# Pacing of the per-group row gathers on the GpSimd queue, with a running count of rows landed per slot

A Trainium2 kernel in raw Bass, reviewed for correctness before it was run.

## The reference

~~~python
import numpy as np
import jax
import jax.numpy as jnp
def _softmax(x, axis=-1):
    return jax.nn.softmax(x, axis=axis)
def _gelu(x):
    return jax.nn.gelu(x, approximate=True)
def _silu(x):
    return jax.nn.silu(x)
def _sigmoid(x):
    return jax.nn.sigmoid(x)
def _layernorm(x, axis=-1, eps=1e-05):
    m = jnp.mean(x, axis=axis, keepdims=True)
    v = jnp.var(x, axis=axis, keepdims=True)
    return (x - m) / jnp.sqrt(v + eps)
def _scatter_add(tgt, idx, src, axis=0):
    return tgt.at[idx].add(src)
def _segment_sum(src, seg, n):
    return jax.ops.segment_sum(src, seg, n)
kernel_name = 'mk_gnn_resnorm_d1_gnn_r8_304728'
def setup_inputs(seed: int=0):
    np.random.seed(seed)
    _w = jnp.asarray
    def _rec_inputs():
        import jax
        import jax.numpy as jnp
        _gk = jax.random.key(seed)
        x = -0.000202 + 1 * jax.random.normal(jax.random.fold_in(_gk, 1), (12500, 64), jnp.float32)
        src = jax.random.randint(jax.random.fold_in(_gk, 2), (400000,), 0, 12500, jnp.int32)
        dst = jax.random.randint(jax.random.fold_in(_gk, 3), (400000,), 0, 12500, jnp.int32)
        _o = jnp.argsort(dst, stable=True)
        src = src[_o]
        dst = dst[_o]
        edge_attr_16 = 0.000196303 + 1.00016 * jax.random.normal(jax.random.fold_in(_gk, 11), (400000, 16), jnp.float32)
        return (x, src, dst, edge_attr_16)
    x, src, dst, edge_attr_16 = _rec_inputs()
    def _L0_gnn_setup():
        import jax, jax.numpy as jnp
        import numpy as np
        N_NODES = 12500
        N_EDGES = 200000
        HIDDEN = 64
        EDGE_DIM = 16
        key = jax.random.key(seed)
        ks = jax.random.split(key, 9)
        x = jax.random.normal(ks[0], (N_NODES, HIDDEN), dtype=jnp.float32)
        edge_index = jax.random.randint(ks[1], (2, N_EDGES), 0, N_NODES, dtype=jnp.int32)
        edge_attr = jax.random.normal(ks[2], (N_EDGES, EDGE_DIM), dtype=jnp.float32)
        s1 = 1.0 / np.sqrt(HIDDEN * 2 + EDGE_DIM)
        s2 = 1.0 / np.sqrt(HIDDEN)
        s3 = 1.0 / np.sqrt(HIDDEN * 2)
        W1 = jax.random.uniform(ks[3], (HIDDEN * 2 + EDGE_DIM, HIDDEN), jnp.float32, -s1, s1)
        b1 = jax.random.uniform(ks[4], (HIDDEN,), jnp.float32, -s1, s1)
        W2 = jax.random.uniform(ks[5], (HIDDEN, HIDDEN), jnp.float32, -s2, s2)
        b2 = jax.random.uniform(ks[6], (HIDDEN,), jnp.float32, -s2, s2)
        W3 = jax.random.uniform(ks[7], (HIDDEN * 2, HIDDEN), jnp.float32, -s3, s3)
        b3 = jax.random.uniform(ks[8], (HIDDEN,), jnp.float32, -s3, s3)
        return {'x': x, 'edge_index': edge_index, 'edge_attr': edge_attr, 'W1': W1, 'b1': b1, 'W2': W2, 'b2': b2, 'W3': W3, 'b3': b3}
    _L0_gnn_all = _L0_gnn_setup()
    _L0_gnn_in = {k: v for k, v in _L0_gnn_all.items() if k in ('W1', 'b1', 'W2', 'b2', 'W3', 'b3')}
    del _L0_gnn_all
    return {'x': x, 'src': src, 'dst': dst, 'edge_attr_16': edge_attr_16, 'L0_gnn_W1': _L0_gnn_in['W1'], 'L0_gnn_b1': _L0_gnn_in['b1'], 'L0_gnn_W2': _L0_gnn_in['W2'], 'L0_gnn_b2': _L0_gnn_in['b2'], 'L0_gnn_W3': _L0_gnn_in['W3'], 'L0_gnn_b3': _L0_gnn_in['b3']}
def reference(x, src, dst, edge_attr_16, L0_gnn_W1, L0_gnn_b1, L0_gnn_W2, L0_gnn_b2, L0_gnn_W3, L0_gnn_b3):
    import jax
    import jax.numpy as jnp
    def _L0_gnn_ref(x, edge_index, edge_attr, W1, b1, W2, b2, W3, b3):
        import jax, jax.numpy as jnp
        import numpy as np
        N_NODES = 12500
        N_EDGES = 200000
        HIDDEN = 64
        EDGE_DIM = 16
        src, dst = (edge_index[0], edge_index[1])
        m_in = jnp.concatenate([x[src], x[dst], edge_attr], axis=-1)
        h = jax.nn.silu(m_in @ W1 + b1)
        messages = jax.nn.silu(h @ W2 + b2)
        agg = jax.ops.segment_sum(messages, dst, num_segments=x.shape[0])
        node_in = jnp.concatenate([x, agg], axis=-1)
        return jax.nn.silu(node_in @ W3 + b3)
    edge_index = jnp.stack([src, dst])
    x = _layernorm(x + _L0_gnn_ref(x, edge_index, edge_attr_16, L0_gnn_W1, L0_gnn_b1, L0_gnn_W2, L0_gnn_b2, L0_gnn_W3, L0_gnn_b3), axis=-1)
    return x
_drawn_inputs = setup_inputs
def setup_inputs(seed=0):
    import zlib
    import numpy as np
    out = dict(_drawn_inputs(seed))
    spreads = {}
    factors = {}
    for name, (base, spread) in spreads.items():
        noise = np.random.default_rng([zlib.crc32(name.encode()), seed]).standard_normal(out[name].shape)
        drawn = base * np.exp(spread * noise) if base else spread * noise
        out[name] = jnp.asarray(drawn.astype(out[name].dtype))
    for name, factor in factors.items():
        out[name] = (out[name] * factor).astype(out[name].dtype)
    return out
~~~

## The kernel before

This version passed the check below.

Parts that the change does not touch are left out, as marked.

~~~python
import concourse.bass as bass
import concourse.mybir as mybir
from contextlib import ExitStack
def gnn_layer(nc, x, src, dst, edge_attr, W1, b1, W2, b2, W3, b3, out):
    F32, I32, F32R = mybir.dt.float32, mybir.dt.int32, mybir.dt.float32r
    ALU, ACT, AX = mybir.AluOpType, mybir.ActivationFunctionType, mybir.AxisListType
    P = 128
    N, H = x.shape
    E, D = edge_attr.shape
    T = 8
    HT = T // 2
    G = P * T
    FULL = E // G
    TT = (E - FULL * G) // P
    assert 0 < TT < T and E == FULL * G + TT * P and 2 * H == P and T * D == P
    NG = FULL + 1
    WIN = P - H - D
    LASTW = N - WIN
    IOTA = slice(WIN, 2 * WIN)
    OH, XS, EA = slice(0, WIN), slice(WIN, WIN + H), slice(WIN + H, P)
    NT = -(-N // P)
    NPAD = NT * P
    N0 = (NT - 1) * P
    NREM = N - N0
    EPS = 1e-5
    C = HT * P
    B = 24
    BODIES = FULL // B
    S = 12
    CH = 8
    RING = 3
    NW = 6
    LEAD = 3
    CHUNKS = FULL // CH
    assert B % S == 0 and B == CH * RING and B % NW == 0 and FULL - CHUNKS * CH < CH - 1 and FULL > BODIES * B
    LT = B * G * N // (E * P)
    LN = LT * P
    PER_GROUP = LN // B
    LOTS = BODIES - 1
    LAST_T = NT - LOTS * LT
    SETTLED = 4
    LOT_READ, LOT_SUM, LOT_ZC, LOT_SILU, LOT_MEAN, LOT_SQ, LOT_STD, LOT_NORM, LOT_STORE = 8, 9, 10, 11, 12, 13, 14, 15, 17
    assert LN % B == 0 and LAST_T == T and LT < T and SETTLED <= LOT_READ
    QF = FULL // P
    QR = FULL - QF * P
    Q = QF + 1
    PER_BODY = 12
    PICKED = T - 1
    PARTS = 2
    HB = C // H
    ROUNDS = 2
    PLACES = ROUNDS * HB
    SETS = -(-NT // PLACES)
    PLACE_MASK = P * (PLACES - 1)
    PIECES = [(r, c) for r in range(ROUNDS) for c in range(SETS) if c * PLACES + r * HB < NT]
    NP = len(PIECES)
    assert P * PLACES * (1 << (SETS - 1).bit_length()) > NPAD and PER_BODY % 2 == 0
    AFTER_SUMS, AFTER_SECOND, AFTER_FIRST = range(3)
    SPOTS = 3 * B
    def spot(piece):
        return piece * SPOTS // (PER_BODY * NP)
    KEY_MASK = sum(P * PLACES << i for i in range((SETS - 1).bit_length())) + P - 1
    BEGUN = [spot(i * NP) for i in range(PER_BODY)]
    HALF = [spot(i * NP + sum(r == 0 for r, _ in PIECES) - 1) for i in range(PER_BODY)]
    ENDED = [spot(i * NP + NP - 1) for i in range(PER_BODY)]
    KEYED = [min(h + 1, e) for h, e in zip(HALF, ENDED)]
    TARGET = [e // 3 + 3 for e in ENDED]
    assert len(set(t % B for t in TARGET)) == PER_BODY and max(TARGET) < B + S
    FIRST_PICK, BODY_OF = min(TARGET), {t % B: i for i, t in enumerate(TARGET)}
    def picked(g):
        i = BODY_OF.get(g % B)
        return i is not None and 0 <= (g - TARGET[i]) // B < BODIES
    def tiles_of(g):
        return TT if g == FULL else T - picked(g)
    def rows_landed(k, v):
        def upto(g):
            return sum(tiles_of(h) for h in range(g % S, g + 1, S))
        if isinstance(k, int):
            return 16 * upto(k * B + v)
        each = upto(2 * B + v) - upto(B + v)
        assert all(upto(q * B + v) == upto(B + v) + (q - 1) * each for q in range(1, BODIES) if q * B + v < FULL)
        return k * (16 * each) + 16 * (upto(B + v) - each)
    ctx = ExitStack()
    with ctx:
        def sb(name, shape, dt=F32):
            return ctx.enter_context(nc.sbuf_tensor(name, shape, dt))
        def pb(name, banks=()):
            return ctx.enter_context(nc.psum_tensor(name, [P, *banks, C], F32))
        def sem(name):
            return ctx.enter_context(nc.semaphore(name))
        node_d = nc.dram_tensor("node_terms", [NPAD, 2 * H], F32, kind="Internal").ap()
        sums = sb("sums", [P, NPAD])
        parts = sb("parts", [P, PARTS, NT, H], F32R)
        edge_in = sb("edge_in", [P, S, T, P])
        src_i = sb("src_i", [P, RING, CH, T], I32)
        dst_i = sb("dst_i", [P, RING, CH, T], I32)
        ea = sb("ea", [P, RING, CH, T * D])
# ... lines 98 to 181 left out
        s_win = [sem(f"window_loaded{w}") for w in range(NW)]
        s_xg = [sem(f"x_gathered{s}") for s in range(S)]
        s_eac = sem("ea_placed")
        s_rel = sem("dst_rel_made")
# ... lines 186 to 233 left out
        ANY = 2
        SRC, DST = 0, 1
        REST = CHUNKS * CH
# ... lines 237 to 249 left out
        BANKS = [(k, min(k + HT, NT)) for k in range(0, NT, HT)]
# ... lines 251 to 253 left out
        def row(w):
            return w.rearrange("(a n) -> a n", a=1)
        def column(w):
            return w.rearrange("(n a) -> n a", a=1)
        msg_all = msg[:, :, :, :].rearrange("p c a f -> p (c a f)")
        def done(k, v):
            return k * B + (v + 1)
        def ring(v):
            return v // CH % RING, v % CH
        def loaded(k, v):
            return k * 16 + 16 * (v // B + 1)
        @block.sync
        def _(sp):
            def load_chunk(c, q):
                sp.dma_start(src_i[:, q, :, :], src_c[c]).then_inc(s_src[q], 16)
                sp.dma_start(dst_i[:, q, :, :], dst_c[c]).then_inc(s_dst[q], 16)
                sp.dma_start(ea[:, q, :, :], ea_c[c]).then_inc(s_ea[q], 16)
            def load_rest(q):
                many = FULL - REST
                sp.dma_start(src_i[:, q, 0:many, :], src_r).then_inc(s_src[q], 16)
                sp.dma_start(dst_i[:, q, 0:many, :], dst_r).then_inc(s_dst[q], 16)
                sp.dma_start(ea[:, q, 0:many, :], ea_r).then_inc(s_ea[q], 16)
                sp.dma_start(src_i[:, q, many, 0:TT], src_t).then_inc(s_tail, 16)
                sp.dma_start(dst_i[:, q, many, 0:TT], dst_t).then_inc(s_tail_dst, 16)
                sp.dma_start(dst_i[:, q, many, TT:T], no_node[:, TT:T]).then_inc(s_tail_dst, 16)
                sp.dma_start(ea[:, q, many, 0:TT * D], ea_t).then_inc(s_tail_ea, 16)
            sp.dma_start(src_i[:, 0, :, :], src_c[0]).then_inc(s_src[0], 16)
            sp.dma_start(dst_g[:, 0:QF, :],
                         dst[0:QF * P * G].rearrange("(q p e) -> p q e", p=P, e=G)).then_inc(s_dst_g, 16)
# ... lines 283 to 291 left out
            sp.dma_start(xs[0:NREM, NT - 1, :], x[N0:N, :]).then_inc(s_x, 16)
            sp.dma_start(src_i[:, 1, :, :], src_c[1]).then_inc(s_src[1], 16)
            sp.dma_start(dst_i[:, 0, :, :], dst_c[0]).then_inc(s_dst[0], 16)
            sp.dma_start(ea[:, 0, :, :], ea_c[0]).then_inc(s_ea[0], 16)
# ... lines 296 to 313 left out
            def store_lot(n, b):
                sp.wait_ge(lots.norm, n + 1)
                sp.dma_start(out[bass.ds(b * LN, LN), :].rearrange("(k p) f -> p k f", p=P), y[:, 0:LT, :]).then_inc(lots.out, 16)
            def body(k, with_lot=True, last=False):
                for u in range(B):
                    if with_lot and u == 0:
                        load_lot(k - 1, k - 1)
                    sp.wait_ge(s_z1, done(k, u))
                    load_window(k * B + (u + NW), u % NW)
                    if u % CH == CH - 1:
                        if not last:
                            load_chunk(k * RING + (RING + u // CH), u // CH)
                        elif u < CH:
                            load_rest(u // CH)
                    if with_lot and u == LOT_STORE:
                        store_lot(k - 1, k - 1)
            def redo(first):
                with sp.Fori(0, LOTS) as b:
                    load_lot(b + first, b)
                    store_lot(b + first, b)
                sp.wait_ge(lots.out, 16 * (first + LOTS + 1))
            for n in range(2):
                sp.wait_ge(s_noded[n], 16 * len(BANKS[n::2]))
            with sp.If(general == 0):
                for g in range(NW):
                    load_window(g, g)
                body(0, with_lot=False)
                with sp.Fori(1, BODIES - 1) as k:
                    body(k)
                body(BODIES - 1, last=True)
                for g in range(BODIES * B + NW, NG):
                    sp.wait_ge(s_z1, g - NW + 1)
                    load_window(g, g % NW)
                sp.wait_ge(lots.out, 16 * (LOTS + 1))
                with sp.If(late == 1):
                    sp.wait_ge(s_sums, 1)
                    redo(LOTS)
            with sp.Else():
                for q in range(RING):
                    sp.wait_ge(s_src[q], 16)
                    sp.wait_ge(s_dst[q], 16)
                    sp.wait_ge(s_ea[q], 16)
                sp.wait_ge(a_clear, 1)
                def load_any(g):
                    sp.dma_start(src_i[:, 0, 0, :], src_v[g]).then_inc(a_load, 16)
                    sp.dma_start(dst_i[:, 0, 0, :], dst_v[g]).then_inc(a_load, 16)
                    sp.dma_start(ea[:, 0, 0, :], ea_v[g]).then_inc(a_load, 16)
                load_any(0)
                with sp.Fori(1, FULL) as g:
                    sp.wait_ge(a_added, g * NT)
                    sp.nop(nofuse=True)
                    load_any(g)
                sp.wait_ge(a_added, FULL * NT)
                sp.dma_start(src_i[:, 0, 0, 0:TT], src_t).then_inc(a_load, 16)
                sp.dma_start(dst_i[:, 0, 0, 0:TT], dst_t).then_inc(a_load, 16)
                sp.dma_start(ea[:, 0, 0, 0:TT * D], ea_t).then_inc(a_load, 16)
                sp.wait_ge(s_sums, 1)
                redo(0)
            first = LOTS * LT
            sp.dma_start(y[:, 0:LAST_T - 1, :], x[first * P:N0, :].rearrange("(k p) f -> p k f", p=P)).then_inc(final.x, 16)
            sp.dma_start(y[0:NREM, LAST_T - 1, :], x[N0:N, :]).then_inc(final.x, 16)
            sp.dma_start(term[:, :, :], node_v[:, first:NT, H:2 * H]).then_inc(final.term, 16)
            sp.wait_ge(final.norm, 1)
            sp.dma_start(out[first * P:N0, :].rearrange("(k p) f -> p k f", p=P), y[:, 0:LAST_T - 1, :]).then_inc(final.out, 16)
            sp.dma_start(out[N0:N, :], y[0:NREM, LAST_T - 1, :]).then_inc(final.out, 16)
            sp.wait_ge(final.out, 32)
        @block.gpsimd
        def _(pool):
            nc.gpsimd.memset(ident[:], 0.0).then_inc(s_ident, 1)
            pool.wait_ge(s_ident, 1)
            nc.gpsimd.affine_select(out=ident[:], in_=ident[:], compare_op=ALU.not_equal, fill=1.0, base=0,
                                    pattern=[[-1, P]], channel_multiplier=1).then_inc(s_ident, 1)
            nc.gpsimd.iota(iota[:], pattern=[[1, P]], base=0, channel_multiplier=0,
                           allow_small_or_imprecise_dtypes=True).then_inc(s_const, 1)
            nc.gpsimd.iota(early[:], pattern=[[P * PER_GROUP, Q]], base=-PER_GROUP * SETTLED, channel_multiplier=PER_GROUP,
                           allow_small_or_imprecise_dtypes=True).then_inc(s_const, 1)
            nc.gpsimd.iota(key_of[:], pattern=[[P * PLACES, SETS]], base=0, channel_multiplier=1,
                           allow_small_or_imprecise_dtypes=True).then_inc(s_const, 1)
            nc.gpsimd.iota(place_of[:], pattern=[[P, PLACES]], base=0, channel_multiplier=0,
                           allow_small_or_imprecise_dtypes=True).then_inc(s_const, 1)
            def gather(indices, to_slot, tiles, arrived):
                for t in range(tiles):
                    pool.indirect_dma_start(
                        out=edge_in[:, to_slot, t, XS], out_offset=None, in_=x[:, :],
                        in_offset=bass.IndirectOffsetOnAxis(ap=indices[:, t:t + 1], axis=0),
                    ).then_inc(arrived, 16)
            def fill(k, v, tiles):
                q, column_of = ring(v)
                if column_of == 0:
                    pool.wait_ge(s_src[q], loaded(k, v))
                    pool.nop(nofuse=True)
                gather(src_i[:, q, column_of, :], v % S, tiles, s_xg[v % S])
            for g in range(S):
                fill(0, g, tiles_of(g))
            pool.wait_ge(s_flag, 1)
            general = pool.value_load(flags_i[0:1, 0:1], min_val=0, max_val=1)
            with pool.If(general == 0):
                def refill(k, v, tiles):
                    pool.wait_ge(s_in_T, done(k, v - S))
                    pool.nop(nofuse=True)
                    fill(k, v, tiles)
                turns = (FULL - S) // B
                with pool.Fori(0, turns) as k:
                    for v in range(S, S + B):
                        refill(k, v, T - ((v % B) in BODY_OF))
                for g in range(S + turns * B, FULL):
                    refill(0, g, tiles_of(g))
                pool.wait_ge(s_in_T, FULL - S + 1)
                pool.wait_ge(s_tail, 16)
                gather(src_i[:, ring(FULL)[0], FULL % CH, :], FULL % S, TT, s_xg[FULL % S])
            with pool.Else():
                def gather_both(tiles):
                    gather(src_i[:, 0, 0, :], SRC, tiles, a_gath[SRC])
                    gather(dst_i[:, 0, 0, :], DST, tiles, a_gath[DST])
                with pool.Fori(0, FULL) as g:
                    pool.wait_ge(a_load, g * 48 + 48)
                    pool.nop(nofuse=True)
                    gather_both(T)
                pool.wait_ge(a_load, FULL * 48 + 48)
                gather_both(TT)
        @block.scalar
        def _(act):
            act.wait_ge(s_zeroed, 2)
            loads = [(w_in[XS, w, :], W1[0:H, :]) for w in range(NW)]
            loads += [(w_in[EA, w, :], W1[2 * H:2 * H + D, :]) for w in range(NW)]
            loads += [(w_dst[XS, :], W1[H:2 * H, :])]
            for a in range(2):
                half = slice(a * H, a * H + H)
                loads += [(w_node[half, a, 0, :], W1[H:2 * H, :]), (w_node[half, a, 1, :], W3[0:H, :]),
                          (w3a[half, :], W3[H:2 * H, :]), (w2_bd[half, half], W2), (b1_col[half, :], column(b1))]
            loads += [(b2_rep[:, :], row(b2).to_broadcast([P, H])), (b_node[:, 1, :], row(b3).to_broadcast([P, H]))]
            assert len(loads) == n_weights
            for to, of in loads:
                act.dma_start(to, of).then_inc(s_w, 16)
            nc.scalar.activation(tables[:, :], zero_col[:, :], ACT.Silu, bias=zero_col[:, :])
            for n, (a, b) in enumerate(BANKS):
                act.wait_ge(s_xT, n + 1)
                if n >= 2:
                    act.wait_ge(s_node, n - 1)
                nc.scalar.copy(in_T[:, n % 2, 0:(b - a) * H], in_ps[:, n % 2, 0:(b - a) * H]).then_inc(s_xTc, 1)
            act.wait_ge(s_split, 2 * len(BANKS))
            nc.scalar.copy(sums[:, NPAD // 2:NPAD], zero_col[:, :].to_broadcast([P, NPAD - NPAD // 2])).then_inc(s_clear, 1)
            def place_ea(k, v, tail=False):
                q, column_of = ring(v)
                act.wait_ge(s_ea[q], loaded(k, v))
                if tail:
                    act.wait_ge(s_tail_ea, 16)
                nc.scalar.copy(edge_in[:, v % S, :, EA],
                               ea[:, q, column_of, :].rearrange("p (t d) -> p t d", d=D)).then_inc(s_eac, 1)
            def copy_inputs(k, v):
                act.wait_ge(s_in_T, done(k, v))
                nc.scalar.copy(in_T[:, :, :], in_ps[:, :, :]).then_inc(s_in_c, 1)
            def first_silu(k, v):
                act.wait_ge(s_z1, done(k, v))
                nc.scalar.activation(h_T[:, :], z1_ps[:, :], ACT.Silu, bias=b1_col[:, :]).then_inc(s_h, 1)
            def second_silu(k, v):
                act.wait_ge(s_biased, done(k, v))
                nc.scalar.activation(z2_ps[:, :], z2_ps[:, :], ACT.Silu, bias=zero_col[:, :]).then_inc(s_msg, 1)
            act.wait_ge(s_flag, 1)
            general = act.value_load(flags_i[0:1, 0:1], min_val=0, max_val=1)
            late = act.value_load(flags_i[1:2, 0:1], min_val=0, max_val=1)
            def read_lot(n, b):
                nc.scalar.copy(lot_T[:, :], sums[:, bass.ds(b * LN, LN)]).then_inc(lots.read, 1)
            def update(of, n, m):
                act.wait_ge(of.summed, n + 1)
                nc.scalar.activation(term[:, 0:m, :], term[:, 0:m, :], ACT.Silu, bias=zero_col[:, :]).then_inc(of.upd, 1)
            def deviation(of, n, m):
# ... lines 481 to 483 left out
            def step(k, u, with_lot=False):
                copy_inputs(k, u + 1)
                if not (isinstance(k, int) and k * B + u + LEAD > FULL):
                    place_ea(k, u + LEAD, tail=isinstance(k, int) and k * B + u + LEAD == FULL)
                second_silu(k, u)
                if with_lot and u == LOT_READ:
                    act.wait_ge(s_added, k * B + SETTLED)
                    read_lot(k - 1, k - 1)
                if with_lot and u == LOT_SILU:
                    update(lots, k - 1, LT)
                if with_lot and u == LOT_STD:
                    deviation(lots, k - 1, LT)
                first_silu(k, u + 1)
# ... lines 497 to 502 left out
            with act.If(general == 0):
# ... lines 504 to 509 left out
                with act.Fori(1, BODIES) as k:
                    for u in range(B):
                        step(k, u, with_lot=True)
                for u in range(FULL - BODIES * B):
                    step(BODIES, u)
# ... lines 515 to 517 left out
            with act.Else():
                def any_group(g, loaded_to, tiles):
                    act.wait_ge(a_load, loaded_to)
                    nc.scalar.copy(edge_in[:, SRC, 0:tiles, EA],
                                   ea[:, 0, 0, 0:tiles * D].rearrange("p (t d) -> p t d", d=D)).then_inc(a_eac, 1)
                    act.wait_ge(a_z1, g + 1)
                    nc.scalar.activation(h_T[:, :], z1_ps[:, :], ACT.Silu, bias=b1_col[:, :]).then_inc(a_h, 1)
# ... lines 525 to 534 left out
        def _(dve):
# ... lines 536 to 553 left out
            nc.vector.tensor_reduce(lo[:, :], dst_g[:, :, :], AX.X, ALU.min)
            step_of(nc.vector.tensor_scalar(base_g[:, :], dst_g[:, :, 0], float(LASTW), None, ALU.min))
            dve.wait_ge(s_ident, 2)
            for q in range(Q):
                last = nc.vector.tensor_scalar(base_diag[:, q, :], ident[:, :], base_g[:, q:q + 1], None, ALU.mult)
            step_of(last)
            dve.wait_ge(s_const, 4)
            nc.vector.tensor_copy(agg_ps[:, IOTA], iota[:, OH])
            nc.vector.tensor_sub(hi[:, :], hi[:, :], base_g[:, :])
            nc.vector.tensor_scalar(early[:, :], early[:, :], float(PER_GROUP * (FULL - SETTLED)), None, ALU.min)
            step_of(nc.vector.tensor_sub(lo[:, :], base_g[:, :], lo[:, :]))
            nc.vector.tensor_sub(early[:, :], early[:, :], base_g[:, :])
# ... lines 566 to 569 left out
            def at_ends(dst_of, first, last, n, out_of):
# ... lines 571 to 573 left out
                step_of(nc.vector.tensor_tensor(first, first, last, ALU.max))
                return nc.vector.tensor_reduce(out_of, first, AX.XY, ALU.min)
            for q in range(Q):
                step_of(at_ends(dst_g[:, q, :].rearrange("p (r t) -> p r t", t=T), at_first.rearrange("p (r t) -> p r t", t=T),
# ... lines 578 to 587 left out
            step_of(nc.vector.tensor_copy(base_i[:, :], z1_ps[0:1, 0:Q * P]))
            nc.vector.tensor_scalar(flags_i[:, :], outside_all[:, :], 0.0, None, ALU.is_gt).then_inc(s_flag, 1)
            dve.wait_ge(s_x, 16 * 2)
            dve.wait_ge(s_w, 16 * n_weights)
# ... lines 592 to 605 left out
            def window_start(g):
                return dve.value_load(base_i[0:1, bass.ds(g, 1)], min_val=0, max_val=LASTW)
            def prepare(k, v, tail=False):
                q, column_of = ring(v)
                dve.wait_ge(s_dst[q], loaded(k, v))
                if tail:
                    dve.wait_ge(s_tail_dst, 16 * 2)
                nc.vector.tensor_scalar(dst_rel[:, v % 2, :], dst_i[:, q, column_of, :], base_bc[:, bass.ds(k * B + v, 1)], None,
                                        ALU.subtract).then_inc(s_rel, 1)
                dve.wait_ge(s_rel, done(k, v))
                nc.vector.tensor_scalar(beyond[:, v % 4, :], dst_rel[:, v % 2, :], dst_rel[:, v % 2, 0:1], None, ALU.is_gt)
                nc.vector.tensor_tensor(
                    edge_in[:, v % S, :, OH], agg_ps[:, IOTA].unsqueeze(1).to_broadcast([P, T, WIN]),
                    dst_rel[:, v % 2, :].unsqueeze(2).to_broadcast([P, T, WIN]), ALU.is_equal).then_inc(s_oh, 1)
            def bias_z2():
                return nc.vector.tensor_add(msg[:, :, :, :].rearrange("p c a f -> p (c a) f"),
                                            z2_ps[:, :].rearrange("p (k f) -> p k f", f=H),
                                            b2_rep[:, :].unsqueeze(1).to_broadcast([P, T, H]))
# ... lines 624 to 652 left out
            def find_rows(k, i):
                v = TARGET[i % PER_BODY] + i // PER_BODY * B
                n = k * PER_BODY + i
                q, column_of = ring(v)
                dve.wait_ge(s_src[q], loaded(k, v))
                of = src_i[:, q, column_of, PICKED:PICKED + 1]
                nc.vector.tensor_scalar(find_i[:, 0:1], of, KEY_MASK, None, ALU.bitwise_and).then_inc(s_find, 1)
                nc.vector.tensor_scalar(find_i[:, 1:2], of, PLACE_MASK, None, ALU.bitwise_and).then_inc(s_find, 1)
                dve.wait_ge(s_find, n * 3 + 2)
                nc.vector.tensor_copy(find[:, :], find_i[:, :]).then_inc(s_find, 1)
                dve.wait_ge(s_find, n * 3 + 3)
                nc.vector.tensor_scalar(key_diag[:, :], ident[:, :], find[:, 0:1], None, ALU.mult).then_inc(s_diag, 1)
                for r in range(ROUNDS):
                    nc.vector.tensor_tensor(hot_place[r][:, i % 2, :], place_of[:, r * HB:r * HB + HB],
# ... lines 667 to 672 left out
            def pick(k, i, r):
# ... lines 674 to 677 left out
                if r == 0:
                    nc.vector.tensor_mul(kept[:, :, :], rows, hot).then_inc(s_picked, 1)
                else:
                    dve.wait_ge(s_picked, n * ROUNDS + 1)
                    dve.nop(nofuse=True)
                    nc.vector.copy_predicated(kept[:, :, :], hot, rows).then_inc(s_picked, 1)
            def place_rows(k, i):
# ... lines 685 to 725 left out
            def normalise(of, n, m):
# ... lines 727 to 729 left out
                nc.vector.tensor_mul(y[:, 0:m, :], y[:, 0:m, :],
                                     rstd[:, 0:m].unsqueeze(2).to_broadcast([P, m, H])).then_inc(of.norm, 1)
            def step(k, u, first=False, with_picks=True, with_lot=False):
                if with_lot and u == LOT_READ + 1:
                    dve.wait_ge(lots.read, k)
                if not (first and u == 0):
                    add_messages(k, u - 1)
                if with_picks:
                    beside(k, u, AFTER_SUMS)
                add_bias(k, u)
                at = u + LEAD
                if not (isinstance(k, int) and k * B + at > FULL):
                    prepare(k, at, tail=isinstance(k, int) and k * B + at == FULL)
                if with_picks:
                    beside(k, u, AFTER_SECOND)
                if with_lot and u == LOT_ZC:
                    add_term(lots, k - 1, LT)
                if with_lot and u == LOT_MEAN:
                    mean(lots, k - 1, LT, k * 16)
                if with_lot and u == LOT_SQ:
                    squares(lots, k - 1, LT)
                if with_lot and u == LOT_SQ + 1:
                    variance(lots, k - 1, LT)
                if with_lot and u == LOT_NORM:
                    normalise(lots, k - 1, LT)
                pair_messages(k, u)
# ... lines 756 to 764 left out
            with dve.If(general == 0):
# ... lines 766 to 771 left out
                for u in range(B):
                    step(0, u, first=True)
                with dve.Fori(1, BODIES) as k:
                    for u in range(B):
                        step(k, u, with_lot=True)
                for u in range(FULL - BODIES * B):
                    step(BODIES, u, with_picks=False)
                add_messages(0, FULL - 1)
                add_bias(0, FULL)
                pair_messages(0, FULL, tail=True)
                add_messages(0, FULL)
                dve.wait_ge(s_added, NG)
# ... lines 784 to 786 left out
            with dve.Else():
                any_tiles = edge_in[:, ANY, :, :]
                def any_group(g, loaded_to, tiles):
                    if tiles < T:
                        dve.wait_ge(a_rel, FULL * (NT + 1))
                        nc.vector.memset(dst_rel[:, 0, tiles:T], -1.0)
                    dve.wait_ge(a_load, loaded_to)
                    nc.vector.tensor_copy(dst_rel[:, 0, 0:tiles], dst_i[:, 0, 0, 0:tiles]).then_inc(a_rel, 1)
                    for ends in (SRC, DST):
                        dve.wait_ge(a_T, g * 2 + (ends + 1))
# ... lines 797 to 800 left out
                    with dve.Fori(0, NT) as k:
# ... lines 802 to 805 left out
                        dve.wait_ge(a_oh, g * NT + k + 1)
                        nc.vector.tensor_scalar(dst_rel[:, 0, :], dst_rel[:, 0, :], float(-P), None,
                                                ALU.add).then_inc(a_rel, 1)
                        dve.wait_ge(a_agg, g * NT + k + 1)
                        window = sums[H:P, bass.ds(k * P, P)]
                        nc.vector.tensor_add(window, window, agg_ps[H:P, 0:P]).then_inc(a_added, 1)
                for s in range(S):
                    dve.wait_ge(s_xg[s], 16 * tiles_of(s))
                nc.vector.memset(edge_in[:, SRC:DST + 1, :, :], 0.0).then_inc(a_clear, 1)
                with dve.Fori(0, FULL) as g:
# ... lines 816 to 826 left out
        def _(pe):
            pe.wait_ge(s_ident, 2)
            pe.wait_ge(s_chk, 2)
            nc.tensor.matmul(z1_ps[:, 0:Q * P], ones[:, :], base_diag[:, :, :].rearrange("p q c -> p (q c)"),
                             start=True, stop=True).then_inc(s_base, 1)
            pe.wait_ge(s_chk, 9 + 3 * (Q + 1))
            nc.tensor.transpose(z2_ps[0:2, 0:P], outside[:, :], ident[:, :]).then_inc(s_out_T, 1)
            pe.wait_ge(s_x, 16 * 2)
            pe.wait_ge(s_w, 16 * n_weights)
            for n in range(len(BANKS) + 1):
# ... lines 837 to 844 left out
                if n:
# ... lines 846 to 849 left out
                    for j in range((b - a) // 2):
                        last = nc.tensor.matmul(pick_ps[(n - 1) % 2][:, j * 2 * P:(j + 1) * 2 * P],
                                                in_T[:, (n - 1) % 2, j * P:(j + 1) * P],
                                                w_node[:, :, :, :].rearrange("p a b f -> p (a b f)"), start=True, stop=True)
                    last.then_inc(s_node, 1)
            pe.wait_ge(s_nodec, len(BANKS))
            pe.wait_ge(s_flag, 1)
            def transpose_tiles(s):
                for t in range(T):
                    last = nc.tensor.transpose(in_ps[:, t // HT, t % HT * P:(t % HT + 1) * P],
                                               edge_in[:, s, t, :], ident[:, :])
                return last
            def transpose_inputs(k, v):
                pe.wait_ge(s_oh, done(k, v))
                pe.wait_ge(s_eac, done(k, v))
                pe.wait_ge(s_xg[v % S], rows_landed(k, v))
                i = BODY_OF.get(v % B)
                if i is not None and (not isinstance(k, int) or picked(k * B + v)):
                    pe.wait_ge(s_row, (k + (v - TARGET[i]) // B) * PER_BODY + (i + 1))
                transpose_tiles(v % S).then_inc(s_in_T, 1)
            def first_layer(k, v):
                pe.wait_ge(s_win[v % NW], k * (16 * (B // NW)) + 16 * (v // NW + 1))
                pe.wait_ge(s_in_c, done(k, v))
                nc.tensor.matmul(z1_ps[0:H, :], w_in[:, v % NW, :], in_T[:, 0, :], start=True, stop=True)
                nc.tensor.matmul(z1_ps[H:P, :], w_in[:, v % NW, :], in_T[:, 1, :], start=True, stop=True).then_inc(s_z1, 1)
            def by_edges():
                for c in range(HT):
                    last = nc.tensor.matmul(z2_ps[:, c * P:(c + 1) * P], h_T[:, c * P:(c + 1) * P], w2_bd[:, :],
                                            start=True, stop=True)
                return last
            def second_layer(k, v):
                pe.wait_ge(s_h, done(k, v))
                by_edges().then_inc(s_z2, 1)
            def sum_messages(k, v, tail=False):
                pe.wait_ge(s_pair, done(k, v))
                for i, tile in ((0, 0), (1, TT - 1 if tail else T - 1)):
                    last = nc.tensor.matmul(agg_ps[i * H:(i + 1) * H, OH], pair[:, v % 2, i, :], edge_in[:, v % S, tile, OH],
                                            start=True, stop=True)
                last.then_inc(s_agg, 1)
            def spread_keys(k, i):
                n = k * PER_BODY + i
                if not (isinstance(k, int) and n == 0):
                    pe.wait_ge(s_picked, n * ROUNDS - 1)
                pe.wait_ge(s_diag, n + 1)
                nc.tensor.matmul(pick_ps[0][:, 0:P], ones[:, :], key_diag[:, :], start=True, stop=True).then_inc(s_keys, 1)
            def pick_piece(k, i, piece):
                n = k * PER_BODY + i
# ... lines 897 to 899 left out
                if piece == 0:
                    pe.wait_ge(s_rowsT, n + 1)
                done_with = (r, c + 1) not in PIECES
                for j in range(PARTS):
                    last = nc.tensor.matmul(pick_ps[r][:, 0:(b - a) * H], rows_T[:, i % 2, c, :],
                                            parts[:, j, a:b, :].rearrange("p k f -> p (k f)"),
                                            start=(c == 0 and j == 0), stop=(done_with and j == PARTS - 1))
                if done_with:
                    last.then_inc(s_round, 1)
# ... lines 909 to 917 left out
            def update(of, n, m, lot):
                for t in range(m):
                    last = nc.tensor.matmul(upd_ps[:, t * H:(t + 1) * H], lot[:, t * P:(t + 1) * P], w3a[:, :],
                                            start=True, stop=True)
                last.then_inc(of.z3, 1)
            def step(k, u, first=False, with_picks=True, with_lot=False):
                transpose_inputs(k, u + 1)
                if not (first and u == 0):
                    sum_messages(k, u - 1)
                if with_picks:
                    beside(k, u, AFTER_SUMS)
                second_layer(k, u)
                if with_picks:
                    beside(k, u, AFTER_SECOND)
                if with_lot and u == LOT_SUM:
                    pe.wait_ge(lots.read, k)
                    update(lots, k - 1, LT, lot_T)
# ... lines 935 to 942 left out
            with pe.If(general == 0):
# ... lines 944 to 946 left out
                for u in range(B):
                    step(0, u, first=True)
                with pe.Fori(1, BODIES) as k:
                    for u in range(B):
                        step(k, u, with_lot=True)
                for u in range(FULL - BODIES * B):
                    step(BODIES, u, with_picks=False)
                sum_messages(0, FULL - 1)
                second_layer(0, FULL)
                sum_messages(0, FULL, tail=True)
                pe.wait_ge(lots.summed, LOTS)
                with pe.If(late == 1):
                    redo(LOTS)
            with pe.Else():
                def any_group(g, gathered):
# ... lines 962 to 972 left out
                    pe.wait_ge(a_msg, g + 1)
                    pe.nop(nofuse=True)
                    with pe.Fori(0, NT) as k:
                        pe.wait_ge(a_oh, g * NT + k + 1)
# ... lines 977 to 986 left out
_INS = ["x", "src", "dst", "edge_attr_16", "L0_gnn_W1", "L0_gnn_b1", "L0_gnn_W2", "L0_gnn_b2", "L0_gnn_W3", "L0_gnn_b3"]
def kernel(**inputs):
# ... lines 989 to 994 left out
    for name in _INS:
        a = _np.ascontiguousarray(inputs[name])
        arrays[f"in_{name}_dram"] = a
        args.append(nc.dram_tensor(f"in_{name}_dram", a.shape, _mybir.dt.from_np(a.dtype), kind="ExternalInput").ap())
    out = nc.dram_tensor("out_0_dram", inputs["x"].shape, _mybir.dt.float32, kind="ExternalOutput").ap()
    gnn_layer(nc, *args, out)
    r = _run(nc, [arrays], core_ids=[0])
    return r.results[0]["out_0_dram"]
~~~

## The change

The change limits how many indirect row gathers the GpSimd queue has outstanding during the main refill loop. Before tiles 2, 4 and 6 of a group, the queue waits on the slot's own `s_xg` semaphore until all but one of the gathers already issued have been counted. `landed_already` computes what the semaphore holds before the group begins, so the thresholds stay right over every trip of the loop. The first fills, the last unrolled groups and the general path stay unpaced.

~~~diff
--- before.py
+++ after.py
@@ -390,20 +390,29 @@
             nc.gpsimd.iota(key_of[:], pattern=[[P * PLACES, SETS]], base=0, channel_multiplier=1,
                            allow_small_or_imprecise_dtypes=True).then_inc(s_const, 1)
             nc.gpsimd.iota(place_of[:], pattern=[[P, PLACES]], base=0, channel_multiplier=0,
                            allow_small_or_imprecise_dtypes=True).then_inc(s_const, 1)
-            def gather(indices, to_slot, tiles, arrived):
+            PACED = range(2, T, 2)
+            def gather(indices, to_slot, tiles, arrived, already=None):
                 for t in range(tiles):
+                    if already is not None and t in PACED:
+                        pool.wait_ge(arrived, already + 16 * (t - 1))
+                        pool.nop(nofuse=True)
                     pool.indirect_dma_start(
                         out=edge_in[:, to_slot, t, XS], out_offset=None, in_=x[:, :],
                         in_offset=bass.IndirectOffsetOnAxis(ap=indices[:, t:t + 1], axis=0),
                     ).then_inc(arrived, 16)
+            def landed_already(k, v):
+                def upto(g):
+                    return 16 * sum(tiles_of(h) for h in range(g % S, g, S))
+                return k * (upto(v + B) - upto(v)) + upto(v)
             def fill(k, v, tiles):
                 q, column_of = ring(v)
                 if column_of == 0:
                     pool.wait_ge(s_src[q], loaded(k, v))
                     pool.nop(nofuse=True)
-                gather(src_i[:, q, column_of, :], v % S, tiles, s_xg[v % S])
+                gather(src_i[:, q, column_of, :], v % S, tiles, s_xg[v % S],
+                       None if isinstance(k, int) else landed_already(k, v))
             for g in range(S):
                 fill(0, g, tiles_of(g))
             pool.wait_ge(s_flag, 1)
             general = pool.value_load(flags_i[0:1, 0:1], min_val=0, max_val=1)
~~~

## The check

The check is the build for the chip, then a run in the instruction-level simulator with its race detector on. The run must end, and the outputs must be finite and agree with the reference within bounds. The ways it can end:

A. it passes
B. a data race: two accesses to the same memory (SBUF, PSUM or DRAM) that nothing orders, a PSUM bank conflict among them
C. a semaphore race: a wait that different increments can meet, or an increment or clear that is not ordered with a wait and can change what the wait sees
D. deadlock or hang: instructions wait on each other for ever, whether the build finds the cycle, the simulator stops, or the run times out
E. NaN or inf turns up in an output or on the way
F. wrong values: finite, but they differ from the reference by more than the check allows
G. a read of memory that was never written or still holds another tile's data, or an access out of bounds
H. the build refuses the kernel: no space, an operand or instruction that the hardware rules do not allow, or a check of the builder such as low-precision accumulation
I. the chip stops the program with an error

## The review, before the run

**Constants.** E = 400000 and G = 1024 give FULL = 390, TT = 5, B = 24, S = 12 and BODIES = 16. NP = 13, so ENDED[i] = 6i+5 and TARGET = 4, 6, …, 26. Every even group from 4 up to the end of the loop is a picked group with 7 tiles, and odd groups have 8. Groups 0 and 2 have 8. `turns` = 378 // 24 = 15, so the loop covers groups 12 to 371.

**Base count.** For v = 12, `upto(12)` = 16·8 = 128 and `upto(36) - upto(12)` = 16·(7+7) = 224. Group 12+24k follows group 0 and 2k groups of 7 tiles, which is 128+224k, so the base is exact. For v = 26 it is 128+112 = 240, step 224. Odd slots step by 256. `refill` uses `T - ((v % B) in BODY_OF)`, which agrees with `tiles_of` for all v in 12..35.

**Earlier groups in the slot.** `pool.wait_ge(s_in_T, done(k, v - S))` precedes the fill. The transposes of group g−S follow `pe.wait_ge(s_xg[v % S], rows_landed(k, v))`, which is the slot's full total. At the first new gather the semaphore therefore holds exactly `already`, with nothing in flight on it.

**Deadlock.** Thresholds are already+16, +48 and +80, after 2, 4 and 6 gathers were issued, worth 32, 64 and 96. Each wait can always be met by work already queued, so no cycle appears.

**Data ordering.** The new waits guard no buffer. Slot reuse is still ordered by `s_in_T`, and PE still waits for the full count before reading `edge_in`. Indices still come from `src_i` behind `s_src[q]`. No data race or unwritten read is added, and numerics and shapes are untouched.

**Build.** A threshold linear in the loop variable has the same form as PE's `rows_landed`. The wait followed by `pool.nop(nofuse=True)` is the pattern already used in `refill`. The trip adds 72 waits and 72 nops. Paths with an integer k pass `None`, and `gather_both` omits the argument.

**Least trusted place.** This is `pool.wait_ge(arrived, already + 16 * (t - 1))`. At t = 2 two gathers, tiles 0 and 1, are in flight on the same semaphore, and nothing waits between them. The threshold already+16 can be met by tile 0's increments, by tile 1's, or by a mixture such as 9 from one and 7 from the other.

The Trainium skill's page "DMA: Bandwidth & Descriptors" says that the engines serving one DMA finish independently. It adds that DMAs on one queue are not ordered in completion, and that two DMAs in flight should not share a semaphore when a wait sits between their totals. At t = 4, the threshold already+48 is reached with up to three gathers open: one left over from the first pair, plus tiles 2 and 3. At t = 6 the case is the same.

The wait therefore does not identify which gather has landed. That is harmless to the data, but it is a wait that different increments can meet, which a semaphore race check reports whatever the wait protects.

The rest of the kernel keeps away from this form. `s_src[q]`, `s_dst[q]`, `s_ea[q]`, `s_win[w]` and `s_xg[s]` are split per slot. `s_tail` is apart from `s_src`, `a_gath` is split into SRC and DST, and `s_noded` is split by parity. Visible waits on shared DMA semaphores use whole totals: `s_x` 32, `s_w` 16·n_weights, `a_load` g·48+48. If same-queue completions counted as ordered, much of that splitting would be unnecessary.

**What could save it.** The checker might treat the single GpSimd queue as completing in order, or might ignore waits with no dependent access. Neither is supported by the code shown. The loop runs in the path these inputs should take, since `dst` is sorted and uniform, so the waits will be executed.

A 0.28, B 0.03, C 0.61, D 0.03, E 0.005, F 0.01, G 0.01, H 0.02, I 0.005

Forecast: C

## The result

The version failed with a semaphore race.

~~~text
SemaphoreRace: Pool (I-2013) waits for semaphore $136 x_gathered0 >= 144, which can be met by Pool (I-2004) (incremented it to 144) and also by Pool (I-2007) (incremented it to 160): on hardware the wait may pass after either.
~~~

## The repair

A later version passed the same check. Against the failing version:

~~~diff
--- before.py
+++ after.py
@@ -66,26 +66,31 @@
     KEYED = [min(h + 1, e) for h, e in zip(HALF, ENDED)]
     TARGET = [e // 3 + 3 for e in ENDED]
     assert len(set(t % B for t in TARGET)) == PER_BODY and max(TARGET) < B + S
     FIRST_PICK, BODY_OF = min(TARGET), {t % B: i for i, t in enumerate(TARGET)}
     def picked(g):
         i = BODY_OF.get(g % B)
         return i is not None and 0 <= (g - TARGET[i]) // B < BODIES
     def tiles_of(g):
         return TT if g == FULL else T - picked(g)
-    def rows_landed(k, v):
+    PAIRS = T // 2
+    LAST_PAIR = T - 2
+    def last_of(g):
+        return tiles_of(g) if g == FULL else tiles_of(g) - LAST_PAIR
+    def rows_landed(k, v, bodies=range(1, BODIES)):
         def upto(g):
-            return sum(tiles_of(h) for h in range(g % S, g + 1, S))
+            return sum(last_of(h) for h in range(g + 1))
         if isinstance(k, int):
             return 16 * upto(k * B + v)
-        each = upto(2 * B + v) - upto(B + v)
-        assert all(upto(q * B + v) == upto(B + v) + (q - 1) * each for q in range(1, BODIES) if q * B + v < FULL)
-        return k * (16 * each) + 16 * (upto(B + v) - each)
+        one, two, *_ = bodies
+        each = upto(two * B + v) - upto(one * B + v)
+        assert all(upto(q * B + v) == upto(one * B + v) + (q - one) * each for q in bodies if q * B + v < FULL)
+        return k * (16 * each) + 16 * (upto(one * B + v) - one * each)
     ctx = ExitStack()
     with ctx:
         def sb(name, shape, dt=F32):
             return ctx.enter_context(nc.sbuf_tensor(name, shape, dt))
         def pb(name, banks=()):
             return ctx.enter_context(nc.psum_tensor(name, [P, *banks, C], F32))
         def sem(name):
             return ctx.enter_context(nc.semaphore(name))
         node_d = nc.dram_tensor("node_terms", [NPAD, 2 * H], F32, kind="Internal").ap()
@@ -174,19 +179,20 @@
         s_noded = [sem("node_terms_stored0"), sem("node_terms_stored1")]
         s_clear = sem("sums_cleared")
         s_src = [sem(f"src_loaded{q}") for q in range(RING)]
         s_dst = [sem(f"dst_loaded{q}") for q in range(RING)]
         s_ea = [sem(f"ea_loaded{q}") for q in range(RING)]
         s_tail = sem("tail_src_loaded")
         s_tail_dst = sem("tail_dst_loaded")
         s_tail_ea = sem("tail_ea_loaded")
         s_win = [sem(f"window_loaded{w}") for w in range(NW)]
-        s_xg = [sem(f"x_gathered{s}") for s in range(S)]
+        s_pair_of_x = [sem(f"x_pair_gathered{j}") for j in range(PAIRS - 1)]
+        s_xg = sem("x_gathered")
         s_eac = sem("ea_placed")
         s_rel = sem("dst_rel_made")
         s_oh = sem("onehot_made")
         s_in_T = sem("edge_in_transposed")
         s_in_c = sem("edge_in_copied")
         s_z1 = sem("z1_done")
         s_h = sem("h_done")
         s_z2 = sem("z2_done")
         s_biased = sem("z2_biased")
@@ -385,57 +391,60 @@
                                     pattern=[[-1, P]], channel_multiplier=1).then_inc(s_ident, 1)
             nc.gpsimd.iota(iota[:], pattern=[[1, P]], base=0, channel_multiplier=0,
                            allow_small_or_imprecise_dtypes=True).then_inc(s_const, 1)
             nc.gpsimd.iota(early[:], pattern=[[P * PER_GROUP, Q]], base=-PER_GROUP * SETTLED, channel_multiplier=PER_GROUP,
                            allow_small_or_imprecise_dtypes=True).then_inc(s_const, 1)
             nc.gpsimd.iota(key_of[:], pattern=[[P * PLACES, SETS]], base=0, channel_multiplier=1,
                            allow_small_or_imprecise_dtypes=True).then_inc(s_const, 1)
             nc.gpsimd.iota(place_of[:], pattern=[[P, PLACES]], base=0, channel_multiplier=0,
                            allow_small_or_imprecise_dtypes=True).then_inc(s_const, 1)
-            PACED = range(2, T, 2)
-            def gather(indices, to_slot, tiles, arrived, already=None):
-                for t in range(tiles):
-                    if already is not None and t in PACED:
-                        pool.wait_ge(arrived, already + 16 * (t - 1))
-                        pool.nop(nofuse=True)
+            def gather_tile(indices, to_slot, t, arrived):
                     pool.indirect_dma_start(
                         out=edge_in[:, to_slot, t, XS], out_offset=None, in_=x[:, :],
                         in_offset=bass.IndirectOffsetOnAxis(ap=indices[:, t:t + 1], axis=0),
                     ).then_inc(arrived, 16)
-            def landed_already(k, v):
-                def upto(g):
-                    return 16 * sum(tiles_of(h) for h in range(g % S, g, S))
-                return k * (upto(v + B) - upto(v)) + upto(v)
+            def gather(indices, to_slot, tiles, arrived):
+                for t in range(tiles):
+                    gather_tile(indices, to_slot, t, arrived)
+            TURNS = range((FULL - S) // B)
             def fill(k, v, tiles):
                 q, column_of = ring(v)
                 if column_of == 0:
                     pool.wait_ge(s_src[q], loaded(k, v))
                     pool.nop(nofuse=True)
-                gather(src_i[:, q, column_of, :], v % S, tiles, s_xg[v % S],
-                       None if isinstance(k, int) else landed_already(k, v))
+                for t in range(tiles):
+                    pair, second = t // 2, t % 2
+                    if second and pair:
+                        pool.wait_ge(s_pair_of_x[pair - 1], k * (32 * B) + 32 * (v + 1))
+                        pool.nop(nofuse=True)
+                    elif second and not (isinstance(k, int) and k * B + v == 0):
+                        pool.wait_ge(s_xg, rows_landed(k, v - 1, TURNS))
+                        pool.nop(nofuse=True)
+                    gather_tile(src_i[:, q, column_of, :], v % S, t, s_xg if t >= LAST_PAIR else s_pair_of_x[pair])
             for g in range(S):
                 fill(0, g, tiles_of(g))
             pool.wait_ge(s_flag, 1)
             general = pool.value_load(flags_i[0:1, 0:1], min_val=0, max_val=1)
             with pool.If(general == 0):
                 def refill(k, v, tiles):
                     pool.wait_ge(s_in_T, done(k, v - S))
                     pool.nop(nofuse=True)
                     fill(k, v, tiles)
-                turns = (FULL - S) // B
+                turns = len(TURNS)
                 with pool.Fori(0, turns) as k:
                     for v in range(S, S + B):
                         refill(k, v, T - ((v % B) in BODY_OF))
                 for g in range(S + turns * B, FULL):
                     refill(0, g, tiles_of(g))
                 pool.wait_ge(s_in_T, FULL - S + 1)
                 pool.wait_ge(s_tail, 16)
-                gather(src_i[:, ring(FULL)[0], FULL % CH, :], FULL % S, TT, s_xg[FULL % S])
+                pool.wait_ge(s_xg, rows_landed(0, FULL - 1))
+                gather(src_i[:, ring(FULL)[0], FULL % CH, :], FULL % S, TT, s_xg)
             with pool.Else():
                 def gather_both(tiles):
                     gather(src_i[:, 0, 0, :], SRC, tiles, a_gath[SRC])
                     gather(dst_i[:, 0, 0, :], DST, tiles, a_gath[DST])
                 with pool.Fori(0, FULL) as g:
                     pool.wait_ge(a_load, g * 48 + 48)
                     pool.nop(nofuse=True)
                     gather_both(T)
                 pool.wait_ge(a_load, FULL * 48 + 48)
@@ -812,20 +821,19 @@
                         nc.vector.tensor_tensor(
                             any_tiles, iota[:, :].unsqueeze(1).to_broadcast([P, T, P]),
                             dst_rel[:, 0, :].unsqueeze(2).to_broadcast([P, T, P]), ALU.is_equal).then_inc(a_oh, 1)
                         dve.wait_ge(a_oh, g * NT + k + 1)
                         nc.vector.tensor_scalar(dst_rel[:, 0, :], dst_rel[:, 0, :], float(-P), None,
                                                 ALU.add).then_inc(a_rel, 1)
                         dve.wait_ge(a_agg, g * NT + k + 1)
                         window = sums[H:P, bass.ds(k * P, P)]
                         nc.vector.tensor_add(window, window, agg_ps[H:P, 0:P]).then_inc(a_added, 1)
-                for s in range(S):
-                    dve.wait_ge(s_xg[s], 16 * tiles_of(s))
+                dve.wait_ge(s_xg, rows_landed(0, S - 1))
                 nc.vector.memset(edge_in[:, SRC:DST + 1, :, :], 0.0).then_inc(a_clear, 1)
                 with dve.Fori(0, FULL) as g:
                     any_group(g, g * 48 + 48, T)
                 any_group(FULL, FULL * 48 + 48, TT)
                 dve.wait_ge(a_added, NG * NT)
                 nc.vector.memset(done_mark[:, :], 0.0).then_inc(s_sums, 1)
                 redo(0)
             add_term(final, 0, LAST_T)
             mean(final, 0, LAST_T, 32)
@@ -865,19 +873,19 @@
             pe.wait_ge(s_flag, 1)
             def transpose_tiles(s):
                 for t in range(T):
                     last = nc.tensor.transpose(in_ps[:, t // HT, t % HT * P:(t % HT + 1) * P],
                                                edge_in[:, s, t, :], ident[:, :])
                 return last
             def transpose_inputs(k, v):
                 pe.wait_ge(s_oh, done(k, v))
                 pe.wait_ge(s_eac, done(k, v))
-                pe.wait_ge(s_xg[v % S], rows_landed(k, v))
+                pe.wait_ge(s_xg, rows_landed(k, v))
                 i = BODY_OF.get(v % B)
                 if i is not None and (not isinstance(k, int) or picked(k * B + v)):
                     pe.wait_ge(s_row, (k + (v - TARGET[i]) // B) * PER_BODY + (i + 1))
                 transpose_tiles(v % S).then_inc(s_in_T, 1)
             def first_layer(k, v):
                 pe.wait_ge(s_win[v % NW], k * (16 * (B // NW)) + 16 * (v // NW + 1))
                 pe.wait_ge(s_in_c, done(k, v))
                 nc.tensor.matmul(z1_ps[0:H, :], w_in[:, v % NW, :], in_T[:, 0, :], start=True, stop=True)
                 nc.tensor.matmul(z1_ps[H:P, :], w_in[:, v % NW, :], in_T[:, 1, :], start=True, stop=True).then_inc(s_z1, 1)
~~~

## Which parts matter

Each of these was run through the same check:

- only the part of the repair at lines 75 to 82 (from `def rows_landed(k, v):`) of the failing version: failed with a semaphore race ("SemaphoreRace: PE (I-7339) waits for semaphore $136 x_gathered0 >= 32, which can be met by Pool (I-1703) (incremented it to 16), Pool (I-1706) (incremented it to 32) and also by Pool (I-1721) (incremented it to 112), Pool (I-1724) (incremented it to 128): on hardware the wait may pass after either.")

## Why

**The fault.** The cause is the new pair of lines in `gather`: `if already is not None and t in PACED:` followed by `pool.wait_ge(arrived, already + 16 * (t - 1))`. Each gather adds 16 to the slot's semaphore. Before tile t, t gathers of the group have been issued on it, worth 16·t, but the wait asks for 16·(t − 1). It therefore asks for one gather fewer than the group has issued on that semaphore, without being able to say which one is missing.

**How the message arises.**
- The first trip of the loop begins with group 12, which uses slot 0.
- Group 0 put 8 gathers on that slot, so `landed_already(0, 12)` is 16·8 = 128. The semaphore holds exactly that, because `pool.wait_ge(s_in_T, done(k, v - S))` comes first.
- Tiles 0 and 1 are then issued with no wait between them. In the simulator's order they raise the semaphore to 144 (I-2004) and 160 (I-2007).
- The wait before tile 2 (I-2013) asks for 128 + 16 = 144. The tool reports that the wait may pass after either of the two. Since the engines of a DMA count separately, part of each could meet it as well.

The waits before tiles 4 and 6, at +48 of 64 and +80 of 96, have the same form. The tool stopped at the first.

**What removes it.** The repair gives each pair of tiles a semaphore: `s_pair_of_x[0]` to `[2]` for tiles 0–5, and the single `s_xg` for tiles 6 and 7. The waits move to the odd tiles.

Before tile 3 the queue waits for `k * (32 * B) + 32 * (v + 1)` on pair 0's semaphore. That is 32 per group through this one, which is everything issued there so far. Tile 2 is open at that moment, but it counts on pair 1's semaphore. Tile 5 waits on pair 1 and tile 7 on pair 2 in the same way. Tile 1, except in group 0, waits for the running total through the previous group on `s_xg`, while tile 0 is open on pair 0.

Every such wait needs all increments outstanding on its semaphore, so only one set of gathers can meet it. One gather may still be issued ahead of each wait. This cures the ambiguity and does not merely hide it.

**Lines that follow from the scheme.** `last_of` and the new `rows_landed` count only what lands on `s_xg` (two per full group, one per picked group, TT for the tail). The PE wait, the DVE wait and the wait before the tail gather use the merged `s_xg`. The first fills and the trailing groups are now paced too, since the waits in `fill` also apply when `k` is an integer, except before tile 1 of group 0. `turns = len(TURNS)` still gives 15 and plays no part.

**What the run of a part shows.** With only the `rows_landed` region changed, the check failed elsewhere. PE waited for `x_gathered0 >= 32`, which is 16·`last_of(0)`, while group 0 still put 8 gathers (128) on that per-slot semaphore. The new totals are therefore no cure alone, and they need the new semaphores. That run says nothing about the pacing waits, whose lines it left as they were.

**Not settled.** No run shows whether merging the twelve slot semaphores was needed, or whether waiting for `already + 16 * t` in the old scheme would pass (not run; it would drain the slot's gathers before every paced tile). In a picked group of 7 tiles, the repaired code shows no wait on pair 2 before tile 6. That PE may read tiles 4 and 5 after `s_xg` alone is supported by the passing check, and by the DMA page's account of ordered semaphore writes if all 16 engines post. No visible wait supports it.

## On a chip

Going by the visible code, no wrong data would follow: the early wait guards no buffer, and PE still waits for the slot's full count through `rows_landed` before it reads `edge_in`. The Trainium skill's page "DMA: Bandwidth & Descriptors" says a partial count does not tell which bytes have landed, so on a chip the wait could pass with neither tile 0 nor tile 1 complete, and only the pacing would be looser than written. No chip run is shown.

## The review in hindsight

The forecast of C was right, and it named the line, the threshold and the two gathers that the tool later reported. The deciding step was to ask, at t = 2, how many gathers were open on the same semaphore and whether the threshold was their whole total: "The threshold already+16 can be met by tile 0's increments, by tile 1's, or by a mixture". It then kept the harmlessness to the data apart from what a semaphore check reports. The base of 128 for slot 0 gives the tool's 144 directly.

One small flaw lies in the step to t = 4, "up to three gathers open: one left over from the first pair, plus tiles 2 and 3". By the review's own mixture of 9 and 7, both tiles of the first pair may still be partly open, so four can be open there. This does not touch the verdict.

## What to carry to other kernels

When a change adds a wait on a DMA semaphore, count what has been issued on that semaphore at that point; if the threshold is less than the whole total and more than earlier waits have already confirmed, different DMAs may be able to meet it, even on one queue and even if the wait guards no data. To let one DMA stay in flight past a wait, put it on another semaphore than the ones being waited for, wait for the full total issued on the semaphore being waited for, and check that no further DMA can be issued on that one before the total is reached. When transfers move to other semaphores, change every consumer's threshold in the same step: new totals on old semaphores failed here with a race of their own.
